# A change to a kernel

A Trainium2 kernel in raw Bass. Each change is traced through the code before it is run; then its result is given, and at the end why.

## The inputs

From the reference program:

~~~python
kernel_name = 'mk_xattn_ffn_d4_seqx_r8_e87ed3'
~~~

The reference program's inputs, by name, type and shape:

~~~text
x: float32 [8, 256, 128]
ctx_1024: float32 [8, 256, 128]
mask_BxS_bf1: bool [8, 256]
mask_BxS_ik0: int32 [8, 256]
mask_BxSxS2_ff0: float32 [8, 256, 256]
L0_xattn_W_q: float32 [128, 128]
L0_xattn_W_k: float32 [128, 128]
L0_xattn_W_v: float32 [128, 128]
L0_xattn_W_o: float32 [128, 128]
L0_ffn_w1: float32 [512, 128]
L0_ffn_b1: float32 [512]
L0_ffn_w2: float32 [128, 512]
L0_ffn_b2: float32 [128]
L1_xattn_wq: float32 [128, 128]
L1_xattn_wk: float32 [128, 128]
L1_xattn_wv: float32 [128, 128]
L1_xattn_wo: float32 [128, 128]
L1_xattn_bq: float32 [128]
L1_xattn_bk: float32 [128]
L1_xattn_bv: float32 [128]
L1_xattn_bo: float32 [128]
L1_ffn_w1: float32 [8, 128, 352]
L1_ffn_w3: float32 [8, 128, 352]
L1_ffn_w2: float32 [8, 352, 128]
L2_xattn_ln_g: float32 [128]
L2_xattn_ln_b: float32 [128]
L2_xattn_cln_g: float32 [128]
L2_xattn_cln_b: float32 [128]
L2_xattn_Wq: float32 [128, 1024]
L2_xattn_Wkv: float32 [128, 128]
L2_xattn_Wout: float32 [1024, 128]
L2_xattn_W1: float32 [128, 1024]
L2_xattn_W2: float32 [512, 128]
L2_ffn_centroids: float32 [8, 128]
L2_ffn_ln_g: float32 [8, 128]
L2_ffn_ln_b: float32 [8, 128]
L2_ffn_w1: float32 [8, 128, 512]
L2_ffn_b1: float32 [8, 512]
L2_ffn_w2: float32 [8, 512, 128]
L2_ffn_b2: float32 [8, 128]
L3_xattn_W_Q: float32 [128, 128]
L3_xattn_W_K: float32 [128, 128]
L3_xattn_W_V: float32 [128, 128]
L3_xattn_W_O: float32 [128, 128]
L3_ffn_W_router: float32 [128, 4]
L3_ffn_W1: float32 [4, 128, 512]
L3_ffn_b1: float32 [4, 512]
L3_ffn_Wo: float32 [512, 128]
L3_ffn_bo: float32 [128]
L3_ffn_ln_gamma: float32 [128]
L3_ffn_ln_beta: float32 [128]
~~~

## The kernel

This version passes the check below. Parts that the changes do not touch are left out, as marked.

~~~python
from contextlib import ExitStack
import concourse.bass as bass
from concourse import mybir
F32 = mybir.dt.float32
BF16 = mybir.dt.bfloat16
ALU = mybir.AluOpType
ACT = mybir.ActivationFunctionType
AX = mybir.AxisListType
P = 128
D = 128
NB = 8
S = 256
QT = S // P
NT = NB * QT
LN_EPS = 1e-5
# ... lines 16 to 24 left out
        self.x_all = ctx.enter_context(nc.sbuf_tensor("x_all", [P, NT, D], F32))
        self.ctxT = ctx.enter_context(nc.sbuf_tensor("ctxT", [P, NB * S], F32))
        self.ident = ctx.enter_context(nc.sbuf_tensor("ident", [P, P], F32))
        self.ident_bf = ctx.enter_context(nc.sbuf_tensor("ident_bf", [P, P], BF16))
        self.tri = ctx.enter_context(nc.sbuf_tensor("tri", [P, P], F32))
        self.ones = ctx.enter_context(nc.sbuf_tensor("ones", [P, P], F32))
        self.half = ctx.enter_context(nc.sbuf_tensor("half", [P, 4], F32))
        self.head8 = ctx.enter_context(nc.sbuf_tensor("head8", [P, 16], F32))
        self.head16 = ctx.enter_context(nc.sbuf_tensor("head16", [P, 8], F32))
# ... lines 34 to 37 left out
        self.xnT_all = ctx.enter_context(nc.sbuf_tensor("xnT_all", [P, NB * S], F32))
        self.cnT_all = ctx.enter_context(nc.sbuf_tensor("cnT_all", [P, NB * S], F32))
        self.y_all = ctx.enter_context(nc.sbuf_tensor("y_all", [P, NT, D], F32))
class Phase:
# ... lines 42 to 44 left out
    def sbuf(self, name, shape, dtype=F32):
        return self.ctx.enter_context(self.nc.sbuf_tensor(f"{self.name}_{name}", shape, dtype, align_bytes=64))
    def psum(self, name, shape, dtype=F32):
        return self.ctx.enter_context(self.nc.psum_tensor(f"{self.name}_{name}", shape, dtype))
# ... lines 49 to 54 left out
        sh.retired_ctx, sh.retired = self.sem_ctx, self.sems
# ... lines 56 to 85 left out
        ph = Phase(nc, ctx, "setup")
# ... lines 87 to 181 left out
def dve_layernorm(dve, src, out, stats, moments, stats_done, moments_done, rstd_done, normed, eps, b):
    dve_moments(dve, src, stats, moments, stats_done, moments_done, eps, b)
    dve_normalise(dve, src, out, moments, rstd_done, normed, b)
def pool_rstd(pool, sh, moments, moments_done, rstd_done, b):
    pool.wait_ge(moments_done, (QT + 1) * (b + 1))
    pool.tensor_tensor(moments[:, :, 3:4], moments[:, :, 2:3], sh.half[:, 0:QT].rearrange("p (q o) -> p q o", o=1),
                       ALU.pow).then_inc(rstd_done, 1)
# ... lines 189 to 196 left out
        self.rows = len(pairs) * width
# ... lines 198 to 228 left out
def phase_clipped_attention(nc, sh):
    H, DH, G, U = 16, 8, 4, 8
    STEPS = 4
    W = P // G
    with ExitStack() as ctx:
        ph = Phase(nc, ctx, "l0a")
        w_rows = ph.sbuf("w_rows", [P, 4, D])
        wT = ph.sbuf("wT", [P, 4, D])
        stats = ph.sbuf("stats", [P, QT, 6])
        moments = ph.sbuf("moments", [P, QT, 4])
        xn = ph.sbuf("xn", [P, QT, D])
        xnT = ph.sbuf("xnT", [P, S])
        ctx_now = ph.sbuf("ctx_now", [P, S])
        stacks = Stacks(ph, H, DH)
        v_one = ph.sbuf("v_one", [P, 2, QT, H, W])
        probs = ph.sbuf("probs", [P, 2, G, S])
        outT = ph.sbuf("outT", [P, G, S])
        inverse = ph.sbuf("inverse", [P, QT, H])
        mixed = ph.sbuf("mixed", [P, QT, H, DH])
        mixedT = ph.sbuf("mixedT", [P, S])
        scores = [ph.psum(f"scores{i}", [P, G, S]) for i in range(2)]
        out_sums = ph.psum("out_sums", [P, G, S])
        front_bank = ph.psum("front_bank", [P, 512])
        tail_bank = ph.psum("tail_bank", [P, 512])
# ... lines 253 to 259 left out
        def run(eng, front, unit, finish, tail):
            def one(b, par, first, more):
                for u in range(U):
                    unit(b, par, u, first)
                    if u < STEPS and more:
                        front(b + 1, 1 - par, False, u)
                    if 2 <= u < 2 + STEPS and not first:
                        tail(b - 1, 1 - par, u - 2)
            for step in range(STEPS):
                front(0, 0, True, step)
            one(0, 0, True, True)
            one(1, 1, False, True)
            with eng.Fori(2, NB - 2, 2) as b:
                one(b, 0, False, True)
                one(b + 1, 1, False, True)
            one(NB - 2, 0, False, True)
            one(NB - 1, 1, False, False)
            finish(NB - 1, 1)
            for step in range(STEPS):
                tail(NB - 1, 1, step)
        def nothing(*args):
            pass
# ... lines 282 to 285 left out
            def front(b, par, first, step):
                if step:
                    return
                if not first:
                    sp.wait_ge(stacks.stacked_ready, 16 * stacks.LOADS * b)
                    sp.sem_inc(stacks.free, 1)
                if not (isinstance(b, int) and b < 2):
                    sp.wait_ge(scored, U * (b - 1))
                    sp.sem_inc(stacks.free, 1)
                stacks.load(sp, b, par)
# ... lines 296 to 302 left out
            def front(b, par, first, step):
                if step:
                    return
                if not first:
                    pool.wait_ge(front_filled, 3 * b)
                pool.tensor_copy(ctx_now[:, :], sh.ctxT[:, bass.ds(b * S, S)]).then_inc(ctx_ready, 1)
                pool_rstd(pool, sh, moments, moments_done, rstd_done, b)
# ... lines 310 to 336 left out
            def value_products(b, par, u):
                g, t = u // 2, u % 2
                pe.wait_ge(clipped, U * b + u + 1)
                if u == 0:
                    pe.wait_ge(front_copied, 3 * b + 3)
                if u in (0, 4) and not (isinstance(b, int) and b == 0):
                    pe.wait_ge(out_copied, 2 * b - 1 + u // 4)
                for j in range(G):
                    last = pe.matmul(out_sums[W * j:W * (j + 1), g, :], v_one[:, par, t, G * g + j, :],
                                     probs[:, u % 2, j, :], start=(t == 0), stop=(t == QT - 1))
                last.then_inc(summed, 1)
# ... lines 348 to 393 left out
            def front(b, par, first, step):
                if step == 0:
                    return
                act.wait_ge(front_filled, 3 * b + step)
                if step == 1:
                    act.activation(xnT[:, :], front_bank[:, 0:S], ACT.Copy).then_inc(front_copied, 1)
                elif step == 2:
                    if not first:
                        act.wait_ge(stacks.split, 4 * b)
                    act.activation(stacks.exact[:, 0, :], front_bank[:, 0:S], ACT.Copy, scale=float(DH) ** -0.5)
                    act.activation(stacks.exact[:, 1, :], front_bank[:, S:2 * S], ACT.Copy).then_inc(front_copied, 1)
                else:
                    act.activation(v_one[:, par, :, :, 0:DH],
                                   front_bank[:, 0:S].rearrange("p (t h d) -> p t h d", t=QT, h=H), ACT.Copy).then_inc(front_copied, 1)
            def copy_out(b, half):
                act.wait_ge(summed, U * b + 4 * (half + 1))
                if not (isinstance(b, int) and b == 0):
                    act.wait_ge(tail_filled, 4 * b - 2)
                act.activation(outT[:, 2 * half:2 * half + 2, :], out_sums[:, 2 * half:2 * half + 2, :], ACT.Copy).then_inc(out_copied, 1)
# ... lines 413 to 424 left out
            def front(b, par, first, step):
                if step == 0:
                    if not first:
                        dve.wait_ge(front_filled, 3 * b - 2)
                    rows = [sh.x_all[:, bass.ds(b * QT + q, 1), :].rearrange("p o d -> p (o d)") for q in range(QT)]
                    dve_layernorm(dve, rows, [xn[:, q, :] for q in range(QT)], stats, moments, stats_done,
                                  moments_done, rstd_done, normed, LN_EPS, b)
                elif step == 2:
                    dve.wait_ge(front_copied, 3 * b + 2)
                    if not first:
                        dve.wait_ge(stacks.stored, 16 * b)
                    stacks.split_parts(dve, b)
# ... lines 437 to 482 left out
def phase_ternary_ffn(nc, sh):
    F = 512
    C = F // P
    STEPS = 2 + 2 * 11
    with ExitStack() as ctx:
        ph = Phase(nc, ctx, "l0f")
        step = ph.sem("step")
# ... lines 490 to 499 left out
        stats = ph.sbuf("stats", [P, QT, 6])
        moments = ph.sbuf("moments", [P, QT, 4])
        xn = ph.sbuf("xn", [P, QT, D])
# ... lines 503 to 589 left out
        def _(dve):
# ... lines 591 to 606 left out
            with dve.Fori(0, NB) as b:
                rows = [sh.x_all[:, bass.ds(b * QT + q, 1), :].rearrange("p o d -> p (o d)") for q in range(QT)]
# ... lines 609 to 632 left out
def phase_softmax_attention(nc, sh, multi_query):
    H, G, U = 16, 4, 8
    DH = 64 if multi_query else 8
    W = 64 if multi_query else 32
    C = H * W // P
    CU = C * QT // U
    FC = 5 if multi_query else 3
    after = ["F0", "F1", "F2", "F3", "F4", "T0", "", ""]
    FILLS = range(5) if multi_query else range(2, 5)
    with ExitStack() as ctx:
        ph = Phase(nc, ctx, "l2a" if multi_query else "l1a")
# ... lines 644 to 646 left out
        else:
            w_rows = ph.sbuf("w_rows", [P, 4, D])
            wo_rows = ph.sbuf("wo_rows", [P, H, W])
            wT = ph.sbuf("wT", [P, 3, D])
# ... lines 651 to 653 left out
            stats = ph.sbuf("stats", [P, QT, 6])
            moments = ph.sbuf("moments", [P, QT, 4])
            xn = ph.sbuf("xn", [P, QT, D])
            xnT = ph.sbuf("xnT", [P, S])
            stacks = Stacks(ph, H, DH)
        ctx_now = ph.sbuf("ctx_now", [P, S])
        if multi_query:
            qT = ph.sbuf("qT", [P, 2, C, S])
            kT = ph.sbuf("kT", [P, 2, S])
        wo = ph.sbuf("wo", [P, C, D])
        values = ph.sbuf("values", [P, 2, QT, 1 if multi_query else H, W])
# ... lines 665 to 667 left out
        probs = ph.sbuf("probs", [P, 4, G, S])
        sums = ph.sbuf("sums", [P, 4, G])
        inverse = ph.sbuf("inverse", [P, 4, G])
        probsT = ph.sbuf("probsT", [P, 2, G, QT, P])
        mixedT = ph.sbuf("mixedT", [P, 2, QT, C, P])
        scores = [ph.psum(f"scores{i}", [P, G, S]) for i in range(2)]
        turned = ph.psum("turned", [P, G, QT, P])
        out_sums = ph.psum("out_sums", [P, 512])
# ... lines 676 to 687 left out
        def run(eng, front, unit, finish, tail):
            def one(b, par, first, more):
                before = ("F", FC - 1, b) if isinstance(b, int) and b < 2 else ("T", b - 2)
                for u in range(U):
                    unit(b, par, u, first)
                    for name in after[u].split():
                        kind, k = name[0], int(name[1])
                        if kind == "F" and more:
                            front(b + 1, 1 - par, False, k, before)
                            if k in FILLS:
                                before = ("F", FILLS.index(k), b + 1)
                        if kind == "T" and not first:
                            tail(b - 1, 1 - par, before)
                            before = ("T", b - 1)
# ... lines 702 to 715 left out
        def behind(work, b, par, u, lag, first):
            if u >= lag:
                work(b, par, u - lag)
            elif not first:
                work(b - 1, 1 - par, U + u - lag)
# ... lines 721 to 726 left out
        def nothing(*args):
            pass
        @block.sync
        def _(sp):
            if multi_query:
# ... lines 732 to 736 left out
                def front(b, par, first, k, before):
                    if k:
                        return
                    if not first:
                        sp.wait_ge(mask_ready, 16 * b)
                    if not (isinstance(b, int) and b < 2):
                        sp.wait_ge(mask_used, b - 1)
                    sp.dma_start(mask[:, par, :, :], sh.dram["mask_BxSxS2_ff0"][bass.ds(b, 1), :, :]
                                 .rearrange("o (q p) k -> p (o q) k", p=P)).then_inc(mask_ready, 16)
            else:
# ... lines 747 to 755 left out
                def front(b, par, first, k, before):
                    if k:
                        return
                    if not first:
                        sp.wait_ge(stacks.stacked_ready, 16 * stacks.LOADS * b)
                        sp.sem_inc(stacks.free, 1)
                    if not (isinstance(b, int) and b < 2):
                        sp.wait_ge(scored, U * (b - 1))
                        sp.sem_inc(stacks.free, 1)
                    stacks.load(sp, b, par)
            run(sp, front, nothing, nothing, nothing)
        @block.gpsimd
        def _(pool):
# ... lines 769 to 775 left out
            def scale(b, par, u):
                pool.wait_ge(inverted, U * b + u + 1)
                buf = probs[:, u % 4, :, :]
                pool.tensor_tensor(buf, buf, inverse[:, u % 4, :].unsqueeze(2).to_broadcast([P, G, S]), ALU.mult).then_inc(scaled, 1)
            def front(b, par, first, k, before):
                if k:
                    return
                if not first:
                    pool.wait_ge(front_filled, FC * b)
                source = sh.cnT_all if multi_query else sh.ctxT
                pool.tensor_copy(ctx_now[:, :], source[:, bass.ds(b * S, S)]).then_inc(ctx_ready, 1)
                if not multi_query:
                    pool_rstd(pool, sh, moments, moments_done, rstd_done, b)
# ... lines 789 to 791 left out
        def _(pe):
# ... lines 793 to 805 left out
            def front(b, par, first, k, before):
# ... lines 807 to 843 left out
            def value_products(b, par, u):
# ... lines 845 to 857 left out
            def unit(b, par, u, first):
# ... lines 859 to 865 left out
                for j in range(G):
                    h = G * g + head_of(j)
                    if multi_query:
                        rows = slice(DH * (h % 2), DH * (h % 2 + 1))
# ... lines 870 to 877 left out
            def finish(b, par):
                value_products(b, par, U - 4)
                for u in range(U - 3, U):
                    turn(b, par, u)
                    value_products(b, par, u)
            def tail(b, par, before):
                wait_side_free(pe, before)
                pe.wait_ge(mixed_ready, U * (b + 1))
                for q in range(QT):
                    for c in range(C):
                        last = pe.matmul(side[:, D * q:D * (q + 1)], mixedT[:, par, q, c, :], wo[:, c, :],
                                         start=(c == 0), stop=(multi_query and c == C - 1))
                    if not multi_query:
                        last = pe.matmul(side[:, D * q:D * (q + 1)], sh.ones[0:1, :], bias_rows[:, 1, :], start=False, stop=True)
                last.then_inc(tail_filled, 1)
            run(pe, front, unit, finish, tail)
        @block.scalar
        def _(act):
# ... lines 896 to 905 left out
            def front(b, par, first, k, before):
# ... lines 907 to 933 left out
            def unit(b, par, u, first):
# ... lines 935 to 942 left out
            def finish(b, par):
                for u in range(U - 3, U):
                    copy_turned(b, par, u)
            run(act, front, unit, finish, nothing)
        @block.vector
        def _(dve):
            def front(b, par, first, k, before):
                if multi_query:
                    return
                rows = [sh.x_all[:, bass.ds(b * QT + q, 1), :].rearrange("p o d -> p (o d)") for q in range(QT)]
# ... lines 953 to 970 left out
            def copy_out(b, par, u):
                dve.wait_ge(summed, U * b + u + 1)
                g = u % 4
                dve.tensor_copy(mixedT[:, par, u // 4, CU * g:CU * (g + 1), :], out_view[:, :, :]).then_inc(mixed_ready, 1)
            def unit(b, par, u, first):
# ... lines 976 to 988 left out
            def finish(b, par):
                invert(b, par, U - 1)
                for u in range(U - 4, U):
                    copy_out(b, par, u)
            def tail(b, par, before):
                dve.wait_ge(tail_filled, b + 1)
                rows = sh.x_all[:, bass.ds(b * QT, QT), :]
                if multi_query:
                    dve.tensor_tensor(rows, rows, sh.y_all[:, bass.ds(b * QT, QT), :], ALU.add).then_inc(added, 1)
                    dve.wait_ge(added, b + 1)
                dve.tensor_tensor(rows, rows, side[:, 0:QT * D].rearrange("p (q d) -> p q d", q=QT), ALU.add).then_inc(tail_copied, 1)
            run(dve, front, unit, finish, tail)
        ph.retire(sh)
def phase_expert_ffn(nc, sh):
    E, F, T = 8, 352, 32
    CH = [(0, P), (P, P), (2 * P, F - 2 * P)]
    HALF = 4
    with ExitStack() as ctx:
        ph = Phase(nc, ctx, "l1f")
# ... lines 1008 to 1010 left out
        stats = ph.sbuf("stats", [P, QT, 6])
        moments = ph.sbuf("moments", [P, QT, 4])
        xn = ph.sbuf("xn", [P, QT, D])
# ... lines 1014 to 1041 left out
        def _(pe):
# ... lines 1043 to 1049 left out
            def down_products(u):
                e, half = units[u]
# ... lines 1052 to 1064 left out
            for u, (e, half) in enumerate(units):
                rows = x_expert[:, e, HALF * half:HALF * (half + 1), :].rearrange("p b t -> p (b t)")
# ... lines 1067 to 1093 left out
        def _(dve):
            with dve.Fori(0, NB) as b:
                rows = [sh.x_all[:, bass.ds(b * QT + q, 1), :].rearrange("p o d -> p (o d)") for q in range(QT)]
# ... lines 1097 to 1099 left out
            def add_down(u):
                e, half = units[u]
                dve.wait_ge(down_done, u + 1)
                at = T * (e % 4)
                for j in range(HALF):
                    b = HALF * half + j
                    rows = sh.x_all[at:at + T, QT * b + e // 4, :]
# ... lines 1107 to 1116 left out
def phase_multi_query_inputs(nc, sh):
    F = 512
    C = F // P
    with ExitStack() as ctx:
        ph = Phase(nc, ctx, "l2f")
# ... lines 1122 to 1125 left out
        stats = [ph.sbuf(f"stats{i}", [P, QT, 6]) for i in range(3)]
        moments = [ph.sbuf(f"moments{i}", [P, QT, 4]) for i in range(3)]
# ... lines 1128 to 1139 left out
        stats_done = [ph.sem(f"stats_done{i}") for i in range(3)]
        moments_done = [ph.sem(f"moments_done{i}") for i in range(3)]
        rstd_done = [ph.sem(f"rstd_done{i}") for i in range(3)]
        normed = [ph.sem(f"normed{i}") for i in range(3)]
# ... lines 1144 to 1199 left out
        def _(dve):
            dve.wait_ge(w_loaded, 112)
            with dve.Fori(0, NB) as b:
# ... lines 1203 to 1213 left out
                for j in range(2):
                    dve.tensor_tensor(scaled_rows[:, j, :, :], normed_rows[:, j, :, :],
                                      affine[:, 2 * j, :].unsqueeze(1).to_broadcast([P, QT, D]), ALU.mult).then_inc(scaled, 1)
# ... lines 1217 to 1221 left out
                for q in range(QT):
                    dve.wait_ge(silu_done, QT * b + q + 1)
                    dve.tensor_tensor(hidden[:, q, :], silu[:, q, :], up[:, q, 0, :], ALU.mult).then_inc(hidden_done, 1)
                dve.wait_ge(down_done, b + 1)
                dve.tensor_copy(sh.y_all[:, bass.ds(b * QT, QT), :], down[:, 0:QT * D].rearrange("p (q d) -> p q d", q=QT)).then_inc(y_done, 1)
        ph.retire(sh)
def phase_routed_ffn(nc, sh):
    E, F = 8, 512
    C = F // P
    STEPS = 10
    with ExitStack() as ctx:
        ph = Phase(nc, ctx, "l2r")
# ... lines 1234 to 1240 left out
        stats = [ph.sbuf(f"stats{i}", [P, QT, 6]) for i in range(2)]
        moments = [ph.sbuf(f"moments{i}", [P, QT, 4]) for i in range(2)]
        x_in = ph.sbuf("x_in", [P, QT, D])
        x_inT = ph.sbuf("x_inT", [P, QT, P])
        xn = ph.sbuf("xn", [P, QT, D])
        logits = ph.sbuf("logits", [P, QT, E])
        top = ph.sbuf("top", [P, QT])
        first = ph.sbuf("first", [P, QT])
# ... lines 1249 to 1262 left out
        stats_done = [ph.sem(f"stats_done{i}") for i in range(2)]
        moments_done = [ph.sem(f"moments_done{i}") for i in range(2)]
        rstd_done = [ph.sem(f"rstd_done{i}") for i in range(2)]
        normed = [ph.sem(f"normed{i}") for i in range(2)]
# ... lines 1267 to 1291 left out
        def _(pe):
            pe.wait_ge(w_loaded, 160)
            pe.transpose(small[:, 0:E], cent_rows[:, :], sh.ident[0:E, 0:E]).then_inc(cent_turned, 1)
            pe.wait_ge(cent_copied, 1)
            with pe.Fori(0, NB) as b:
# ... lines 1297 to 1299 left out
                last.then_inc(x_turned, 1)
                pe.wait_ge(x_copied, b + 1)
# ... lines 1302 to 1314 left out
                for q in range(QT):
                    pe.wait_ge(rows_ready, QT * b + q + 1)
                    for g in range(2):
                        if (q, g) != (0, 0):
                            pe.wait_ge(rows_copied, 2 * QT * b + 2 * q + g)
                        for j in range(4):
                            last = pe.transpose(turned[:, g, j, :], expert_rows[:, q, 4 * g + j, :], sh.ident[:, :])
# ... lines 1322 to 1329 left out
                    for c in range(C):
                        last = pe.transpose(turned[:, 0, c, :], relu[:, q, P * c:P * (c + 1)], sh.ident[:, :])
# ... lines 1332 to 1335 left out
                    for g in range(2):
                        for c in range(C):
                            last = pe.matmul(down[:, 4 * g:4 * g + 4, :], reluT[:, q, c, :], w2[:, c, 4 * g:4 * g + 4, :],
                                             start=(c == 0), stop=(c == C - 1))
                    last.then_inc(down_done, 1)
        @block.scalar
        def _(act):
            act.wait_ge(cent_turned, 1)
            act.activation(centT[:, :], small[:, 0:E], ACT.Copy).then_inc(cent_copied, 1)
            with act.Fori(0, NB) as b:
                act.wait_ge(x_turned, b + 1)
                act.activation(x_inT[:, :, :], small[:, 0:S].rearrange("p (q t) -> p q t", q=QT), ACT.Copy).then_inc(x_copied, 1)
# ... lines 1348 to 1351 left out
                act.activation(alpha[:, :, 0], top[:, :], ACT.Exp, scale=-1.0).then_inc(exp_done, 1)
# ... lines 1353 to 1361 left out
        def _(dve):
            with dve.Fori(0, NB) as b:
                n = Counter(STEPS)
                rows = [sh.x_all[:, bass.ds(b * QT + q, 1), :].rearrange("p o d -> p (o d)") for q in range(QT)]
                inner = [x_in[:, q, :] for q in range(QT)]
                dve_layernorm(dve, rows, inner, stats[0], moments[0], stats_done[0], moments_done[0], rstd_done[0], normed[0], LN_EPS, b)
                dve.wait_ge(normed[0], QT * (b + 1))
                dve_layernorm(dve, inner, [xn[:, q, :] for q in range(QT)], stats[1], moments[1], stats_done[1],
                              moments_done[1], rstd_done[1], normed[1], LN_EPS, b)
# ... lines 1371 to 1373 left out
                dve.wait_ge(exp_done, b + 1)
                dve.tensor_scalar(alpha[:, :, 1], alpha[:, :, 0], 1.0, None, ALU.add).then_inc(step, n.up())
                dve.wait_ge(step, n.all(b))
                dve.reciprocal(alpha[:, :, 2], alpha[:, :, 1]).then_inc(step, n.up())
                dve.wait_ge(gather_done, b + 1)
                dve.wait_ge(normed[1], QT * (b + 1))
                dve.tensor_tensor(xn[:, :, :], xn[:, :, :], gathered[:, :, 0, :], ALU.mult).then_inc(step, n.up())
                dve.wait_ge(step, n.all(b))
                dve.tensor_tensor(xn[:, :, :], xn[:, :, :], gathered[:, :, 1, :], ALU.add).then_inc(step, n.up())
                dve.wait_ge(step, n.all(b))
                for q in range(QT):
                    for e in range(E):
                        last = dve.tensor_scalar(expert_rows[:, q, e, :], xn[:, q, :], onehot[:, q, e:e + 1], None, ALU.mult)
                    last.then_inc(rows_ready, 1)
                for q in range(QT):
                    dve.wait_ge(down_done, QT * b + q + 1)
                    for e in range(E):
                        before = bias_out[:, D * q:D * (q + 1)] if e == 0 else y[:, q, :]
                        if e == 0:
                            dve.tensor_copy(y[:, q, :], before).then_inc(selected_step, 1)
                            dve.wait_ge(selected_step, (E + 1) * (QT * b + q) + 1)
                        dve.scalar_tensor_tensor(out=y[:, q, :], in0=down[:, e, :], scalar=onehot[:, q, e:e + 1],
                                                 in1=y[:, q, :], op0=ALU.mult, op1=ALU.add).then_inc(selected_step, 1)
                        dve.wait_ge(selected_step, (E + 1) * (QT * b + q) + e + 2)
                    dve.sem_inc(selected, 1)
                for q in range(QT):
                    dve.scalar_tensor_tensor(out=y[:, q, :], in0=y[:, q, :], scalar=alpha[:, q, 2:3],
                                             in1=x_in[:, q, :], op0=ALU.mult, op1=ALU.add).then_inc(y_done, 1)
                dve.wait_ge(y_done, (QT + 1) * b + QT)
                out_rows = sh.x_all[:, bass.ds(b * QT, QT), :]
                dve.tensor_tensor(out_rows, out_rows, y[:, :, :], ALU.add).then_inc(y_done, 1)
                dve.wait_ge(y_done, (QT + 1) * (b + 1))
                n.close()
# ... lines 1407 to 1460 stand in the diff
                sp.dma_start(w_rows[:, j, :], sh.dram["L3_xattn_" + n]).then_inc(w_loaded, 16)
# ... lines 1462 to 1595 stand in the diff
    C = F // P
    LN3_EPS = 1e-12
    STEPS = 6 + 2
    with ExitStack() as ctx:
        ph = Phase(nc, ctx, "l3f")
        router = ph.sbuf("router", [P, E])
        w1 = ph.sbuf("w1", [P, E, F])
        wo = ph.sbuf("wo", [P, C, D])
        bias1 = ph.sbuf("bias1", [E, F])
        bias_out = ph.sbuf("bias_out", [P, 3, D])
        stats = [ph.sbuf(f"stats{i}", [P, QT, 6]) for i in range(2)]
        moments = [ph.sbuf(f"moments{i}", [P, QT, 4]) for i in range(2)]
        x_in = ph.sbuf("x_in", [P, QT, D])
        x_inT = ph.sbuf("x_inT", [P, QT, P])
        logits = ph.sbuf("logits", [P, QT, E])
        top = ph.sbuf("top", [P, QT])
        first = ph.sbuf("first", [P, QT])
        onehot = ph.sbuf("onehot", [P, QT, E])
        onehotT = ph.sbuf("onehotT", [E, QT, P])
        expert_rows = ph.sbuf("expert_rows", [P, QT, E, D])
        expert_rowsT = ph.sbuf("expert_rowsT", [P, QT, E, P])
        gelu = ph.sbuf("gelu", [P, QT, F])
        geluT = ph.sbuf("geluT", [P, QT, C, P])
        y = ph.sbuf("y", [P, QT, D])
        yn = ph.sbuf("yn", [P, QT, D])
# ... lines 1621 to 1624 left out
        stats_done = [ph.sem(f"stats_done{i}") for i in range(2)]
        moments_done = [ph.sem(f"moments_done{i}") for i in range(2)]
        rstd_done = [ph.sem(f"rstd_done{i}") for i in range(2)]
        normed = [ph.sem(f"normed{i}") for i in range(2)]
        (w_loaded, step, x_turned, x_copied, logits_done, logits_copied, chosen, choice_turned, choice_copied,
         rows_ready, rows_turned, rows_copied, up_done, gelu_done, gelu_turned, gelu_copied, down_done,
         y_ready, stored) = [ph.sem(n) for n in (
             "w_loaded", "step", "x_turned", "x_copied", "logits_done", "logits_copied", "chosen", "choice_turned",
# ... lines 1633 to 1636 left out
        def _(sp):
            sp.dma_start(router[:, :], sh.dram["L3_ffn_W_router"]).then_inc(w_loaded, 16)
            sp.dma_start(bias1[:, :], sh.dram["L3_ffn_b1"]).then_inc(w_loaded, 16)
            for j, n in enumerate(("bo", "ln_gamma", "ln_beta")):
                sp.dma_start(bias_out[:, j, :], sh.dram["L3_ffn_" + n].rearrange("(o d) -> o d", o=1).to_broadcast([P, D])).then_inc(w_loaded, 16)
            sp.dma_start(w1[:, :, :], sh.dram["L3_ffn_W1"].rearrange("e d f -> d e f")).then_inc(w_loaded, 16)
            sp.dma_start(wo[:, :, :], sh.dram["L3_ffn_Wo"].rearrange("(c p) d -> p c d", p=P)).then_inc(w_loaded, 16)
        @block.gpsimd
        def _(pool):
            clear_retired(pool, sh)
            with pool.Fori(0, NB) as b:
                for i in range(2):
                    pool_rstd(pool, sh, moments[i], moments_done[i], rstd_done[i], b)
        @block.tensor
        def _(pe):
            pe.wait_ge(w_loaded, 112)
            with pe.Fori(0, NB) as b:
                pe.wait_ge(normed[0], QT * (b + 1))
                for q in range(QT):
                    last = pe.transpose(small[:, P * q:P * (q + 1)], x_in[:, q, :], sh.ident[:, :])
                last.then_inc(x_turned, 1)
                pe.wait_ge(x_copied, b + 1)
# ... lines 1659 to 1663 left out
                for q in range(QT):
                    last = pe.transpose(small[0:E, P * q:P * (q + 1)], onehot[:, q, :], sh.ident[:, :])
                last.then_inc(choice_turned, 1)
                pe.wait_ge(rows_ready, b + 1)
                for q in range(QT):
                    for e in range(E):
                        last = pe.transpose(turned[:, q, e, :], expert_rows[:, q, e, :], sh.ident[:, :])
# ... lines 1671 to 1677 left out
                for q in range(QT):
                    pe.wait_ge(gelu_done, QT * b + q + 1)
                    for c in range(C):
# ... lines 1681 to 1688 left out
        def _(act):
            with act.Fori(0, NB) as b:
                act.wait_ge(x_turned, b + 1)
                act.activation(x_inT[:, :, :], small[:, 0:S].rearrange("p (q t) -> p q t", q=QT), ACT.Copy).then_inc(x_copied, 1)
# ... lines 1693 to 1706 left out
        def _(dve):
            dve.wait_ge(w_loaded, 112)
            with dve.Fori(0, NB) as b:
                n = Counter(STEPS)
                rows = [sh.x_all[:, bass.ds(b * QT + q, 1), :].rearrange("p o d -> p (o d)") for q in range(QT)]
# ... lines 1712 to 1720 left out
                dve.tensor_tensor(y[:, :, :], x_in[:, :, :], bias_out[:, 0, :].unsqueeze(1).to_broadcast([P, QT, D]), ALU.add).then_inc(y_ready, 1)
                dve.wait_ge(down_done, b + 1)
                dve.wait_ge(y_ready, 3 * b + 1)
                dve.tensor_tensor(y[:, :, :], y[:, :, :], down[:, 0:QT * D].rearrange("p (q d) -> p q d", q=QT), ALU.add).then_inc(y_ready, 1)
# ... lines 1725 to 1728 left out
                dve.tensor_tensor(yn[:, :, :], yn[:, :, :], bias_out[:, 1, :].unsqueeze(1).to_broadcast([P, QT, D]), ALU.mult).then_inc(step, n.up())
                dve.wait_ge(step, n.all(b))
                dve.tensor_tensor(yn[:, :, :], yn[:, :, :], bias_out[:, 2, :].unsqueeze(1).to_broadcast([P, QT, D]), ALU.add).then_inc(step, n.up())
                dve.wait_ge(step, n.all(b))
                out_rows = sh.x_all[:, bass.ds(b * QT, QT), :]
                dve.tensor_tensor(out_rows, out_rows, yn[:, :, :], ALU.add).then_inc(y_ready, 1)
# ... lines 1735 to 1790 left out
def build(nc, dram, out):
    with ExitStack() as ctx:
        sh = Shared(nc, ctx, dram)
# ... lines 1794 to 1803 left out
        with ExitStack() as end:
# ... lines 1805 to 1807 left out
            def _(sp):
                sp.dma_start(out.rearrange("b (q p) d -> p (b q) d", p=P), sh.x_all[:, :, :]).then_inc(stored, 16)
# ... lines 1810 to 1826 left out
~~~

## The check

Each version is built for the chip and then run in the instruction-level simulator with its race detector on. The run must end, and the outputs must be finite and agree with the reference within bounds. A version can fail by a data race, a semaphore race, a deadlock, NaN or inf, wrong values, a read of memory that it has not written, or a refusal by the build. The simulator fills memory that was never written with NaN and refuses most reads of bytes that still belong to an earlier tile. The race detector takes semaphore waits and drains, with what follows from them, as order. Queue order serves between TensorE's matmuls and transposes, except in the row-tile case below; on another engine it does not order a compute instruction's write after an earlier compute instruction's read, whatever the distance. It also counts as data races, when nothing orders them, two engines on one PSUM bank and 32-partition quadrant, reads included; two matmuls from different row tiles of one tiling mode into one bank and quadrant; and two Pool instructions in which different Q7 cores both read or both write the same 16 partitions, the cores being counted from each operand's start partition. A wait on an engine's compute instruction covers its earlier compute instructions. Most reads of SBUF or PSUM bytes last written under another tensor's name are refused, padding included.

## Change 1, to the kernel above

~~~diff
--- before.py
+++ after.py
@@ -1407,54 +1407,65 @@
         ph.retire(sh)
 def phase_head_softmax_attention(nc, sh):
     H, DH, U = 8, 16, 4
+    G = 4
+    W = P // G
+    C = H // G
     with ExitStack() as ctx:
         ph = Phase(nc, ctx, "l3a")
         w_rows = ph.sbuf("w_rows", [P, 4, D])
-        wT = ph.sbuf("wT", [P, 4, D])
-        stats = ph.sbuf("stats", [P, QT, 6])
-        moments = ph.sbuf("moments", [P, QT, 4])
-        xn = ph.sbuf("xn", [P, QT, D])
-        xnT = ph.sbuf("xnT", [P, S])
-        qT = ph.sbuf("qT", [P, S])
+        wo_rows = ph.sbuf("wo_rows", [P, H, W])
+        wT = ph.sbuf("wT", [P, 3, D])
+        wo = ph.sbuf("wo", [P, C, D])
+        stats = ph.sbuf("stats", [P, NT, 6])
+        moments = ph.sbuf("moments", [P, NT, 4])
+        xn = ph.sbuf("xn", [P, NT, D])
         ctx_now = ph.sbuf("ctx_now", [P, S])
         q_head = ph.sbuf("q_head", [P, 2, H, S])
         kT = ph.sbuf("kT", [P, 2, S])
-        values = ph.sbuf("values", [P, 2, QT, H, DH])
+        values = ph.sbuf("values", [P, 2, QT, H, W])
         largest = ph.sbuf("largest", [P, 2, P])
         lowered = ph.sbuf("lowered", [P, 2, H, P])
-        probs = ph.sbuf("probs", [P, 2, H, P])
+        probs = ph.sbuf("probs", [P, 4, H, P])
         total = ph.sbuf("total", [P, 2, P])
-        inverse = ph.sbuf("inverse", [P, 2, P])
-        shares = ph.sbuf("shares", [P, 2, H, P])
-        mixed = ph.sbuf("mixed", [P, QT, D])
-        mixedT = ph.sbuf("mixedT", [P, S])
+        inverse = ph.sbuf("inverse", [P, P])
+        mixedT = ph.sbuf("mixedT", [P, 2, QT, C, P])
         scores = [ph.psum(f"scores{i}", [P, H, P]) for i in range(2)]
         out_sums = [ph.psum(f"out_sums{i}", [P, 512]) for i in range(QT)]
         front_bank = ph.psum("front_bank", [P, 512])
         tail_bank = ph.psum("tail_bank", [P, 512])
-        names = ["w_loaded", "w_turned", "w_copied", "stats_done", "moments_done", "rstd_done",
-                 "normed", "front_filled", "front_copied", "ctx_ready", "q_split", "scored", "exp_done",
-                 "max_ready", "lowered_ready", "totalled", "inverted", "shared", "summed", "mixed_ready", "tail_filled", "tail_copied"]
-        (w_loaded, w_turned, w_copied, stats_done, moments_done, rstd_done, normed, front_filled,
-         front_copied, ctx_ready, q_split, scored, exp_done, max_ready, lowered_ready, totalled, inverted, shared, summed, mixed_ready,
+        names = ["w_loaded", "padded", "w_turned", "w_copied", "stats_done", "moments_done", "rstd_done",
+                 "normed", "x_turned", "x_copied", "front_filled", "front_copied", "ctx_ready", "scored", "exp_done",
+                 "max_ready", "lowered_ready", "totalled", "inverted", "shared", "summed", "out_copied", "tail_filled", "tail_copied"]
+        (w_loaded, padded, w_turned, w_copied, stats_done, moments_done, rstd_done, normed, x_turned, x_copied, front_filled,
+         front_copied, ctx_ready, scored, exp_done, max_ready, lowered_ready, totalled, inverted, shared, summed, out_copied,
          tail_filled, tail_copied) = [ph.sem(n) for n in names]
         block = ctx.enter_context(nc.Block())
-        def batches(eng, front, unit, drain, tail):
-            front(0, 0, True)
+        def run(eng, front, unit, finish, tail):
             def one(b, par, first, more):
                 for u in range(U):
                     unit(b, par, u, first)
-                    if u == 1 and more:
-                        front(b + 1, 1 - par, False)
-                drain(b, par, first)
-                tail(b, par)
+                    if u < 2 and more:
+                        front(b + 1, 1 - par, False, u)
+                    if u == 3 and not first:
+                        tail(b - 1, 1 - par)
+            for step in range(2):
+                front(0, 0, True, step)
             one(0, 0, True, True)
-            one(1, 1, True, True)
+            one(1, 1, False, True)
             with eng.Fori(2, NB - 2, 2) as b:
                 one(b, 0, False, True)
                 one(b + 1, 1, False, True)
             one(NB - 2, 0, False, True)
             one(NB - 1, 1, False, False)
+            finish(NB - 1, 1)
+            tail(NB - 1, 1)
+        def behind(work, b, par, u, lag, first):
+            if u >= lag:
+                work(b, par, u - lag)
+            elif not first:
+                work(b - 1, 1 - par, U + u - lag)
+        def nothing(*args):
+            pass
         @block.sync
         def _(sp):
             for j, n in enumerate(("W_Q", "W_K", "W_V", "W_O")):
@@ -1462,134 +1473,165 @@
         @block.gpsimd
         def _(pool):
             clear_retired(pool, sh)
-            def front(b, par, first):
+            pool.memset(values[:, :, :, :, :], 0.0).then_inc(padded, 1)
+            pool.memset(wo_rows[:, :, :], 0.0).then_inc(padded, 1)
+            pool.wait_ge(moments_done, NT + 1)
+            pool.tensor_tensor(moments[:, :, 3:4], moments[:, :, 2:3],
+                               sh.half[:, 0:1].unsqueeze(2).to_broadcast([P, NT, 1]), ALU.pow).then_inc(rstd_done, 1)
+            pool.wait_ge(padded, 2)
+            pool.wait_ge(w_loaded, 64)
+            pool.tensor_copy(wo_rows[:, :, 0:DH], w_rows[:, 3, :].rearrange("p (h d) -> p h d", h=H)).then_inc(padded, 1)
+            def front(b, par, first, step):
+                if step:
+                    return
                 if not first:
-                    pool.wait_ge(front_filled, 3 * b)
+                    pool.wait_ge(front_filled, 2 * b)
                 pool.tensor_copy(ctx_now[:, :], sh.ctxT[:, bass.ds(b * S, S)]).then_inc(ctx_ready, 1)
-                pool_rstd(pool, sh, moments, moments_done, rstd_done, b)
-            def share(b, u):
+            def share(b, par, u):
+                pool.wait_ge(totalled, U * b + u + 1)
+                pool.tensor_tensor(inverse[:, :], sh.ones[:, :], total[:, u % 2, :], ALU.divide).then_inc(inverted, 1)
                 pool.wait_ge(inverted, U * b + u + 1)
-                if not (isinstance(b, int) and b == 0 and u < 2):
-                    pool.wait_ge(summed, U * b + u - 1)
-                pool.tensor_tensor(shares[:, u % 2, :, :], probs[:, u % 2, :, :],
-                                   inverse[:, u % 2, :].unsqueeze(1).to_broadcast([P, H, P]), ALU.mult).then_inc(shared, 1)
-            batches(pool, front, lambda b, par, u, first: share(b, u - 1) if u else None,
-                    lambda b, par, first: share(b, U - 1), lambda *a: None)
+                buf = probs[:, u, :, :]
+                pool.tensor_tensor(buf, buf, inverse[:, :].unsqueeze(1).to_broadcast([P, H, P]), ALU.mult).then_inc(shared, 1)
+            run(pool, front, lambda b, par, u, first: behind(share, b, par, u, 1, first),
+                lambda b, par: share(b, par, U - 1), nothing)
         @block.tensor
         def _(pe):
             pe.wait_ge(w_loaded, 64)
-            for j in range(4):
+            for j in range(3):
                 last = pe.transpose(front_bank[:, P * j:P * (j + 1)], w_rows[:, j, :], sh.ident[:, :])
             last.then_inc(w_turned, 1)
-            pe.wait_ge(w_copied, 1)
-            def front(b, par, first):
-                pe.wait_ge(normed, QT * (b + 1))
-                if not first:
-                    pe.wait_ge(front_copied, 3 * b)
-                for q in range(QT):
-                    last = pe.transpose(front_bank[:, P * q:P * (q + 1)], xn[:, q, :], sh.ident[:, :])
-                last.then_inc(front_filled, 1)
-                pe.wait_ge(front_copied, 3 * b + 1)
-                pe.wait_ge(ctx_ready, b + 1)
-                pe.matmul(front_bank[:, 0:S], wT[:, 0, :], xnT[:, :], start=True, stop=True)
-                pe.matmul(front_bank[:, S:2 * S], wT[:, 1, :], ctx_now[:, :], start=True, stop=True).then_inc(front_filled, 1)
-                pe.wait_ge(front_copied, 3 * b + 2)
-                for t in range(QT):
-                    last = pe.matmul(front_bank[:, D * t:D * (t + 1)], ctx_now[:, P * t:P * (t + 1)], wT[:, 2, :],
-                                     start=True, stop=True)
-                last.then_inc(front_filled, 1)
-            def value_products(b, par, u, first):
+            for g in range(NT // 4):
+                pe.wait_ge(normed, 4 * (g + 1))
+                if g >= 2:
+                    pe.wait_ge(x_copied, g - 1)
+                for j in range(4):
+                    last = pe.transpose(out_sums[g % 2][:, P * j:P * (j + 1)], xn[:, 4 * g + j, :], sh.ident[:, :])
+                last.then_inc(x_turned, 1)
+            pe.wait_ge(padded, 3)
+            for c in range(C):
+                last = pe.transpose(tail_bank[:, P * c:P * (c + 1)],
+                                    wo_rows[:, G * c:G * (c + 1), :].rearrange("p g d -> p (g d)"), sh.ident[:, :])
+            last.then_inc(w_turned, 1)
+            pe.wait_ge(w_copied, 2)
+            pe.wait_ge(x_copied, NT // 4)
+            def front(b, par, first, step):
+                if step == 0:
+                    pe.wait_ge(ctx_ready, b + 1)
+                    if not first:
+                        pe.wait_ge(front_copied, 2 * b)
+                    pe.matmul(front_bank[:, 0:S], wT[:, 0, :], sh.xnT_all[:, bass.ds(b * S, S)], start=True, stop=True)
+                    pe.matmul(front_bank[:, S:2 * S], wT[:, 1, :], ctx_now[:, :], start=True, stop=True).then_inc(front_filled, 1)
+                else:
+                    pe.wait_ge(front_copied, 2 * b + 1)
+                    for t in range(QT):
+                        last = pe.matmul(front_bank[:, D * t:D * (t + 1)], ctx_now[:, P * t:P * (t + 1)], wT[:, 2, :],
+                                         start=True, stop=True)
+                    last.then_inc(front_filled, 1)
+            def value_products(b, par, u):
                 q, t = u // 2, u % 2
                 pe.wait_ge(shared, U * b + u + 1)
-                if u == 0:
-                    pe.wait_ge(front_copied, 3 * b + 3)
-                    if not (isinstance(b, int) and b == 0):
-                        pe.wait_ge(mixed_ready, QT * b)
-                for h in range(H):
-                    last = pe.matmul(out_sums[q][:, DH * h:DH * (h + 1)], shares[:, u % 2, h, :], values[:, par, t, h, :],
-                                     start=(t == 0 and h == 0), stop=(t == QT - 1), skip_group_check=True)
+                if t == 0 and not (isinstance(b, int) and b == 0):
+                    pe.wait_ge(out_copied, QT * (b - 1) + q + 1)
+                for c in range(C):
+                    for j in range(G):
+                        last = pe.matmul(out_sums[q][W * j:W * (j + 1), P * c:P * (c + 1)], values[:, par, t, G * c + j, :],
+                                         probs[:, u, G * c + j, :], start=(t == 0 and c == 0), stop=(t == QT - 1), skip_group_check=True)
                 last.then_inc(summed, 1)
             def unit(b, par, u, first):
                 q, t = u // 2, u % 2
                 if u == 0:
-                    pe.wait_ge(q_split, b + 1)
-                if not (first and par == 0 and u < 2):
+                    pe.wait_ge(front_copied, 2 * (b + 1))
+                if not (first and u < 2):
                     pe.wait_ge(lowered_ready, U * b + u - 1)
                 for g in range(2):
                     last = pe.matmul(scores[u % 2][:, 4 * g:4 * g + 4, :], kT[:, par, P * t:P * (t + 1)],
                                      q_head[:, par, 4 * g:4 * g + 4, P * q:P * (q + 1)], start=True, stop=True)
                 last.then_inc(scored, 1)
-                if u:
-                    value_products(b, par, u - 1, first)
+                behind(value_products, b, par, u, 2, first)
+            def finish(b, par):
+                value_products(b, par, U - 2)
+                value_products(b, par, U - 1)
             def tail(b, par):
-                pe.wait_ge(mixed_ready, QT * (b + 1))
-                for q in range(QT):
-                    last = pe.transpose(tail_bank[:, P * q:P * (q + 1)],
-                                        mixed[:, q, :], sh.ident[:, :])
+                pe.wait_ge(out_copied, QT * (b + 1))
+                if not (isinstance(b, int) and b == 0):
+                    pe.wait_ge(tail_copied, b)
+                for q in range(QT):
+                    for c in range(C):
+                        last = pe.matmul(tail_bank[:, D * q:D * (q + 1)], mixedT[:, par, q, c, :], wo[:, c, :],
+                                         start=(c == 0), stop=(c == C - 1))
                 last.then_inc(tail_filled, 1)
-                pe.wait_ge(tail_copied, 2 * b + 1)
-                for q in range(QT):
-                    last = pe.matmul(tail_bank[:, D * q:D * (q + 1)], mixedT[:, P * q:P * (q + 1)], wT[:, 3, :],
-                                     start=True, stop=True)
-                last.then_inc(tail_filled, 1)
-            batches(pe, front, unit, lambda b, par, first: value_products(b, par, U - 1, first), tail)
+            run(pe, front, unit, finish, tail)
         @block.scalar
         def _(act):
             act.wait_ge(w_turned, 1)
-            act.activation(wT[:, :, :], front_bank[:, :].rearrange("p (j d) -> p j d", j=4), ACT.Copy).then_inc(w_copied, 1)
-            def front(b, par, first):
-                act.wait_ge(front_filled, 3 * b + 1)
-                act.activation(xnT[:, :], front_bank[:, 0:S], ACT.Copy).then_inc(front_copied, 1)
-                act.wait_ge(front_filled, 3 * b + 2)
-                act.activation(qT[:, :], front_bank[:, 0:S], ACT.Copy, scale=float(DH) ** -0.5)
-                act.activation(kT[:, par, :], front_bank[:, S:2 * S], ACT.Copy).then_inc(front_copied, 1)
-                act.wait_ge(front_filled, 3 * b + 3)
-                act.activation(values[:, par, :, :, :],
-                               front_bank[:, 0:S].rearrange("p (t h d) -> p t h d", t=QT, h=H), ACT.Copy).then_inc(front_copied, 1)
+            act.activation(wT[:, :, :], front_bank[:, 0:3 * P].rearrange("p (j d) -> p j d", j=3), ACT.Copy).then_inc(w_copied, 1)
+            for g in range(NT // 4):
+                act.wait_ge(x_turned, g + 1)
+                act.activation(sh.xnT_all[:, 4 * P * g:4 * P * (g + 1)], out_sums[g % 2][:, :], ACT.Copy).then_inc(x_copied, 1)
+            act.wait_ge(w_turned, 2)
+            act.activation(wo[:, :, :], tail_bank[:, 0:C * P].rearrange("p (c d) -> p c d", c=C), ACT.Copy).then_inc(w_copied, 1)
+            act.wait_ge(padded, 2)
+            def front(b, par, first, step):
+                act.wait_ge(front_filled, 2 * b + step + 1)
+                if step == 0:
+                    for h in range(H):
+                        act.activation(q_head[:, par, h, :], front_bank[:, 0:S], ACT.Copy, scale=sh.head16[:, h:h + 1])
+                    act.activation(kT[:, par, :], front_bank[:, S:2 * S], ACT.Copy, scale=float(DH) ** -0.5).then_inc(front_copied, 1)
+                else:
+                    act.activation(values[:, par, :, :, 0:DH],
+                                   front_bank[:, 0:S].rearrange("p (t h d) -> p t h d", t=QT, h=H), ACT.Copy).then_inc(front_copied, 1)
+            def copy_out(b, par, u):
+                if u % 2 == 0:
+                    return
+                act.wait_ge(summed, U * b + u + 1)
+                if not (isinstance(b, int) and b < 2):
+                    act.wait_ge(tail_filled, b - 1)
+                act.activation(mixedT[:, par, u // 2, :, :], out_sums[u // 2][:, 0:C * P].rearrange("p (c q) -> p c q", c=C),
+                               ACT.Copy).then_inc(out_copied, 1)
             def unit(b, par, u, first):
                 act.wait_ge(lowered_ready, U * b + u + 1)
-                if not (first and par == 0 and u < 2):
-                    act.wait_ge(shared, U * b + u - 1)
-                act.activation(probs[:, u % 2, :, :], lowered[:, u % 2, :, :], ACT.Exp).then_inc(exp_done, 1)
-            batches(act, front, unit, lambda *a: None, lambda *a: None)
+                if not first:
+                    act.wait_ge(summed, U * b + u - 3)
+                act.activation(probs[:, u, :, :], lowered[:, u % 2, :, :], ACT.Exp).then_inc(exp_done, 1)
+                behind(copy_out, b, par, u, 3, first)
+            def finish(b, par):
+                copy_out(b, par, 1)
+                copy_out(b, par, 3)
+            run(act, front, unit, finish, nothing)
         @block.vector
         def _(dve):
-            def front(b, par, first):
-                if not first:
-                    dve.wait_ge(front_filled, 3 * b - 2)
-                rows = [sh.x_all[:, bass.ds(b * QT + q, 1), :].rearrange("p o d -> p (o d)") for q in range(QT)]
-                dve_layernorm(dve, rows, [xn[:, q, :] for q in range(QT)], stats, moments, stats_done,
-                              moments_done, rstd_done, normed, LN_EPS, b)
-                dve.wait_ge(front_copied, 3 * b + 2)
-                for h in range(H):
-                    last = dve.tensor_scalar(q_head[:, par, h, :], qT[:, :], sh.head16[:, h:h + 1], None, ALU.mult)
-                last.then_inc(q_split, 1)
-            def sum_heads(b, u):
+            for n in range(NT):
+                dve.bn_stats(stats[:, n, :], sh.x_all[:, n, :]).then_inc(stats_done, 1)
+            dve.wait_ge(stats_done, NT)
+            for n in range(NT):
+                dve.bn_aggr(moments[:, n, 0:2], stats[:, n, :]).then_inc(moments_done, 1)
+            dve.wait_ge(moments_done, NT)
+            dve.tensor_scalar(moments[:, :, 2:3], moments[:, :, 1:2], LN_EPS, None, ALU.add).then_inc(moments_done, 1)
+            dve.wait_ge(rstd_done, 1)
+            for n in range(NT):
+                dve.tensor_scalar(xn[:, n, :], sh.x_all[:, n, :], moments[:, n, 0:1], moments[:, n, 3:4],
+                                  ALU.subtract, ALU.mult).then_inc(normed, 1)
+            def sum_heads(b, par, u):
                 dve.wait_ge(exp_done, U * b + u + 1)
-                dve.tensor_reduce(total[:, u % 2, :], probs[:, u % 2, :, :].rearrange("p h q -> p q h"), AX.X, ALU.add).then_inc(totalled, 1)
-                dve.wait_ge(totalled, U * b + u + 1)
-                dve.reciprocal(inverse[:, u % 2, :], total[:, u % 2, :]).then_inc(inverted, 1)
+                if not (isinstance(b, int) and b == 0 and u < 2):
+                    dve.wait_ge(shared, U * b + u - 1)
+                dve.tensor_reduce(total[:, u % 2, :], probs[:, u, :, :].rearrange("p h q -> p q h"), AX.X, ALU.add).then_inc(totalled, 1)
             def unit(b, par, u, first):
                 dve.wait_ge(scored, U * b + u + 1)
                 dve.tensor_reduce(largest[:, u % 2, :], scores[u % 2][:, :, :].rearrange("p h q -> p q h"), AX.X, ALU.max).then_inc(max_ready, 1)
                 dve.wait_ge(max_ready, U * b + u + 1)
-                if not (first and par == 0 and u < 2):
+                if not (first and u < 2):
                     dve.wait_ge(exp_done, U * b + u - 1)
                 dve.tensor_tensor(lowered[:, u % 2, :, :], scores[u % 2][:, :, :],
                                   largest[:, u % 2, :].unsqueeze(1).to_broadcast([P, H, P]), ALU.subtract).then_inc(lowered_ready, 1)
-                if u:
-                    sum_heads(b, u - 1)
+                behind(sum_heads, b, par, u, 1, first)
             def tail(b, par):
-                dve.wait_ge(summed, U * (b + 1))
-                for q in range(QT):
-                    dve.tensor_copy(mixed[:, q, :], out_sums[q][:, 0:D]).then_inc(mixed_ready, 1)
-                dve.wait_ge(tail_filled, 2 * b + 1)
-                dve.tensor_copy(mixedT[:, :], tail_bank[:, 0:S]).then_inc(tail_copied, 1)
-                dve.wait_ge(tail_filled, 2 * b + 2)
+                dve.wait_ge(tail_filled, b + 1)
                 rows = sh.x_all[:, bass.ds(b * QT, QT), :]
                 dve.tensor_tensor(rows, rows, tail_bank[:, 0:S].rearrange("p (q d) -> p q d", q=QT),
                                   ALU.add).then_inc(tail_copied, 1)
-            batches(dve, front, unit, lambda b, par, first: sum_heads(b, U - 1), tail)
+            run(dve, nothing, unit, lambda b, par: sum_heads(b, par, U - 1), tail)
         ph.retire(sh)
 def phase_hard_expert_ffn(nc, sh):
     E, F = 4, 512
~~~

### Trace

1. The diff in order.
 - Constants G=4, W=32, C=2. wo_rows, wT (3 blocks), wo, whole-input stats/moments/xn, values padded to W, probs with 4 slots, one inverse, mixedT with 2 parities. xnT, qT, shares and mixed go.
 - Semaphores padded, x_turned, x_copied, out_copied come; q_split and mixed_ready go.
 - `run`: front in two steps, tail of b-1 at u==3, finish.
 - Pool: memsets, one rstd for 16 tiles, wo_rows copy, ctx_now, divide, in-place scaling of probs.
 - PE: weight turns, xn turns through out_sums, wo turns through tail_bank, front, column-tiled value products, tail.
 - ACT: copies, q_head by head16, copy_out, exp.
 - DVE: layernorm up front, sum_heads, tail.

2. Shapes. wo_rows[:, 4c:4c+4, :] is [128,128]; its turn puts row 32j+d of head 4c+j on partition 32j+d, zeros on d≥16. out_sums[q][32j:32j+32, 128c:128c+128] takes values [128 keys, 32] as stationary and probs [128 keys, 128 queries] as moving. mixedT [128, 2, 128] is then stationary against wo[:, c, :]. Scores put keys on partitions and (h, query) in the free axis. The maximum over heads is per key and query, as before. Softmax over heads, then shares, fits the old meaning. W_O was transposed as a whole before; the padded form transposes the same columns h*16+d, so wo rows match.

3. Scale. Old qT carried DH^-0.5 and q_head the head mask. Now q_head = q·head16 and kT = k·0.25, so the product is the same. head16 is [P,8], a per-partition pointer for activation Copy; values of head16 are as in the DVE form before.

4. PSUM has 8 banks: each scores tensor [128,8,128] fp32 is 4096 bytes, two banks; two of them use four, out_sums two, front and tail one each. Total 8, unchanged.

5. Can first_mm clear another group's bits? In value_products, t==0: c=0, j=0..3 start at quadrants j separately; each clears its own quadrant of the bank. Then c=1 without start finds bits clear on columns 128..255 and overwrites. t==1 accumulates. The Trainium skill on PSUM states that clearing is per bank × quadrant. The leftover bits from the xn turns into out_sums are cleared by those starts. Order c outer, j inner: start on (c=0,j) precedes (c=1,j). All four outputs use full 128 rows, so these are column tiles, not row tiles.

6. PE prologue. w turns into front_bank; xn turns g=0,1 need normed 4, 8; g=2 waits x_copied 1, g=3 waits 2. ACT waits w_turned 1, then x_turned 1..4, then w_turned 2. PE waits padded 3 before the second w turn. Pool reaches padded 3 after rstd (moments_done 17: NT bn_aggr plus one) and w_loaded 64, and padded 2. DVE needs only rstd_done. No circle: DVE stats → Pool rstd → DVE normed → PE → ACT. w_copied 2 comes from two ACT increments in order.
 Could w_turned or padded be a semaphore race? padded: two Pool memsets, then a copy after wait 2. ACT waits padded ≥ 2, which only both memsets can meet before the copy; the copy can also raise it, yet follows the wait for 2. moments_done: DVE waits 16, then the add makes 17.
 `dve.wait_ge(rstd_done, 1)` orders column 3; columns 0 come from awaited bn_aggr. stats_done is awaited. xn tiles each have one writer.

7. x_all reads: earlier phases wrote it; the retired phase boundary was used by the earlier layernorm as well. DVE tail of batch b writes x_all[b rows] after the layernorm read it on DVE. Queue order does not order a write after an earlier read on DVE. The normed increments must reach DVE: DVE's tail waits tail_filled, which follows from PE, which waited normed 16. Closed by that chain. sh.xnT_all is written by ACT here; was it written earlier by phase_multi_query_inputs and read in l2a by PE? That phase retired with a Block end, so the order is the same kind as x_all. Each ACT copy covers 512 columns; PE waits x_copied 4. Column layout: tile n at 128n, batch b at 256b. Matches.

8. Front. ctx_now: Pool b waits front_filled 2b, i.e. both steps of batch b-1, which read ctx_now. PE step 0 waits ctx_ready b+1 and front_copied 2b; step 1 waits front_copied 2b+1, then overwrites front_bank. ACT step s waits 2b+s+1. First: front_bank is free of the w turn after w_copied 2. Good. ACT's first front_bank read is also after its own wT copy.
 Deadlock on the order? PE one(0): unit 0 waits front_copied 2, given by ACT front(0) steps 0 and 1, both before ACT unit 0. Then PE front(1, step 0) after unit 0; ACT front(1, step 0) after ACT unit 0, needing lowered_ready 1 from DVE, needing scored 1. It flows. PE front(1, step 1) after unit 1 waits front_copied 3, which ACT gives after its unit 0. Pool ctx copy(1) follows Pool unit 0, empty at first; in later trips it is share(b-1, 3), needing totalled 4b, i.e. DVE sum_heads(b-1,3) in DVE unit(b,0) after lowering b,0. PE unit (b,0) has been issued already. Flows.

9. q_head/kT parity slots: ACT front(b+1) at u=0 of b writes slot of b-1, read by PE scores of b-1 to scored 4b. ACT unit(b,0) waited lowered_ready 4b+1, which followed scored 4b+1. Closed. values slot par of b+1: last read by value_products(b-1, 3), at PE unit(b,1). ACT front(b+1, step 1) comes after ACT unit(b,1), whose waits are lowered_ready 4b+2, summed 4b+u-3 = 4b-2. The read of (b-1,3) is summed 4b. Does front_filled supply it? Front step 1 waits front_filled 2(b+1)+2, from PE front(b+1, step 1) issued after unit(b,1), which ran value_products(b-1, U+1-2=3) first. A wait covers earlier TensorE instructions, so closed. For b=1, value_products(0,3) is in unit(1,1); front(2, step 1) follows it.

10. probs slot u: exp(b,u) waits summed 4b+u-3, the value product of (b-1,u) is number 4(b-1)+u+1 = 4b+u-3. Exact. PE issues (b-1,u): u=0,1 in unit(b-1,2..3); u=2 in unit(b,0), u=3 in unit(b,1). PE unit(b,2) needs lowered_ready 4b+1, fine. For exp(b,2): value product (b-1,2), needs share of it, no dependence on exp(b,2).
 `first` is True only for b=0, so exp(1,u) waits. At b=0 slots are fresh.
 Does exp (write) also follow Pool and DVE reads? summed implies shared, implies totalled.

11. lowered slot u%2: DVE waits exp_done 4b+u-1, i.e. exp (b,u-2). largest: the reduce of u rewrites slot u%2 read by tensor_tensor two units back; needs order with that DVE read. scored 4b+u+1 came after PE waited lowered_ready 4b+u-1, which is that instruction's increment. Closed. The PE guard `not (first and u < 2)` applies also to b=1, u=0: lowered_ready 3. Good.

12. total[u%2]: reduce waits shared 4b+u-1, i.e. the share of u-2, whose divide read total. inverse is single: divide(u) rewrites what the multiply of share(u-1) read on the Pool queue, and for u > 0 the two Pool instructions stand next to each other but for `pool.wait_ge(totalled, U * b + u + 1)`. What supplies that the multiply (u-1) has finished? totalled(u) follows DVE's wait on shared 4b+u-1, which is the multiply of u-2, not u-1. Global numbers: share k raises shared to k+1. For k=1 DVE waits nothing on shared (b=0, u<2), so divide(1) follows only totalled 2 (from exp 1). Multiply(0) may still be reading inverse.

13. Test of other routes for step 12. For k=2 in batch 0, DVE waits shared 1, covering multiply(0) only, while multiply(1) is the reader. Middle trip b=4, u=2: reader multiply index 17 gives shared 18; DVE waited 4·4+2-1=17, one short. exp(b,u) waits summed 4b+u-3=15, older still. Pool's own `pool.wait_ge(inverted, ...)` orders the divide before its multiply, not the multiply before the next divide. Pool front's wait at b=4 for batch 5 is on front_filled 10, raised by PE after unit(3 or 4 of the front chain), and value_products lag two; it names no later share than those, and it stands after only one of four shares. Nothing orders the write. The check says queue order outside TensorE does not order a write after an earlier read, and the Trainium skill on GPSIMD says completion does not hold back the next Pool instruction.

14. Remaining places. out_sums: PE t==0 waits out_copied 2(b-1)+q+1, exact. mixedT slot: copy_out for b waits tail_filled b-1, the tail of b-2, exact. tail_bank: PE waits tail_copied b; DVE raises one per batch. Pool ALU.divide of SBUF tensors is decided by the builder; sh.ones is fp32 [P,P], and pow is accepted there already.

15. Forecast: the dependencies across engines count out correctly, but the single inverse buffer is rewritten by the next Pool divide with no wait on the previous multiply, from the second share on. That is certain on every schedule for the detector and comes ahead of any value check, so a data race is expected.

Verdict before the run: it fails with a data race (chance of passing: 12 in 100).

### Result

The version was refused by the build.

~~~text
AssertionError: tensor_tensor on nc.gpsimd: divide with in0 dt.float32, in1 dt.float32 and out dt.float32 has no Pool-engine datapath: with a floating-point out the Pool engine runs only pow, or add, subtract and mult on floating-point inputs (neuron-cc: NCC_IBIR766 "the Pool engine only supports pow/add/subtract/mult for float TensorTensor", or NCC_IXCG966 / NCC_IXCG083 when in0 is a 32- or 64-bit integer); use nc.vector.tensor_tensor
  line 1446, in one: unit(b, par, u, first)
  line 1496, in <lambda>: run(pool, front, lambda b, par, u, first: behind(share, b, par, u, 1, first),
  line 1464, in behind: work(b, par, u - lag)
  line 1492, in share: pool.tensor_tensor(inverse[:, :], sh.ones[:, :], total[:, u % 2, :], ALU.divide).then_inc(inverted, 1)
~~~

## Trying a fix

The build refuses the `ALU.divide` in `share`, line 1492: by the message, a Pool `tensor_tensor` with a floating-point output runs only pow, or add, subtract and mult on floating-point inputs. Change 1 set this off by moving the reciprocal from DVE's `sum_heads` to Pool; step 14 had left it to the builder. The refusal hides the race of steps 12 and 13: divide k+1 rewrites the one `inverse` buffer without a wait for multiply k. A repair can form the reciprocal on an engine that has it and keep two live inverses apart. DVE already has `total` and waits `shared` at 4b+u-1, which is multiply u-2. With `inverse` in two slots, that wait frees the slot of u, so the reciprocal belongs there, after a wait on `totalled`. The in-place multiply stays on Pool.

~~~diff
--- before.py
+++ after.py
@@ -1428,5 +1428,5 @@
         probs = ph.sbuf("probs", [P, 4, H, P])
         total = ph.sbuf("total", [P, 2, P])
-        inverse = ph.sbuf("inverse", [P, P])
+        inverse = ph.sbuf("inverse", [P, 2, P])
         mixedT = ph.sbuf("mixedT", [P, 2, QT, C, P])
         scores = [ph.psum(f"scores{i}", [P, H, P]) for i in range(2)]
@@ -1489,9 +1489,7 @@
                 pool.tensor_copy(ctx_now[:, :], sh.ctxT[:, bass.ds(b * S, S)]).then_inc(ctx_ready, 1)
             def share(b, par, u):
-                pool.wait_ge(totalled, U * b + u + 1)
-                pool.tensor_tensor(inverse[:, :], sh.ones[:, :], total[:, u % 2, :], ALU.divide).then_inc(inverted, 1)
                 pool.wait_ge(inverted, U * b + u + 1)
                 buf = probs[:, u, :, :]
-                pool.tensor_tensor(buf, buf, inverse[:, :].unsqueeze(1).to_broadcast([P, H, P]), ALU.mult).then_inc(shared, 1)
+                pool.tensor_tensor(buf, buf, inverse[:, u % 2, :].unsqueeze(1).to_broadcast([P, H, P]), ALU.mult).then_inc(shared, 1)
             run(pool, front, lambda b, par, u, first: behind(share, b, par, u, 1, first),
                 lambda b, par: share(b, par, U - 1), nothing)
@@ -1618,4 +1616,6 @@
                     dve.wait_ge(shared, U * b + u - 1)
                 dve.tensor_reduce(total[:, u % 2, :], probs[:, u, :, :].rearrange("p h q -> p q h"), AX.X, ALU.add).then_inc(totalled, 1)
+                dve.wait_ge(totalled, U * b + u + 1)
+                dve.reciprocal(inverse[:, u % 2, :], total[:, u % 2, :]).then_inc(inverted, 1)
             def unit(b, par, u, first):
                 dve.wait_ge(scored, U * b + u + 1)
~~~

No divide is left on Pool. `inverted` follows the reduce, so Pool scales `probs` only after DVE has read it, and `shared` at 4b+u-1 frees both the `total` and the `inverse` slot. The new wait is on DVE's own preceding instruction, so it closes no circle. The second slot costs 512 bytes per partition. The remaining risk is a fault later in the rewritten phase, such as the pointer scale of `q_head` or the column-tiled groups. Chance of passing: 77 in 100.

The patched version passed the check.

The run confirms that the patched version builds and passes; it was not run on a chip. The patch cures the fault: no divide is left on Pool. It gives up the move of the reciprocal to Pool and the single `inverse` buffer, while the in-place scaling stays. The refusal came before any race check, and the second slot was not run alone, so its need rests on the stated rules.

## Why change 1 failed

The deciding rule comes from the builder: the list of Pool operations for a floating-point output has no divide, and `inverse`, `ones` and `total` are all F32. The build stops while the Pool stream is traced, so no order or data is checked. Before the change, `dve.reciprocal` formed the inverse on DVE, and Pool did only a multiply there.

On a chip. The build refuses this version, so no program exists and nothing reaches a chip.

The trace in hindsight. Step 14 went wrong. It says "Pool ALU.divide of SBUF tensors is decided by the builder; sh.ones is fp32 [P,P], and pow is accepted there already." It left to the builder whether divide is legal there without weighing it, and took pow's acceptance as support. The printed code gave a warning: the other printed Pool `tensor_tensor` calls use only `ALU.pow` and `ALU.mult`, and the removed line did the reciprocal on `dve`.

Step 15 forecast a data race as certain, which the run did not bear out: it overlooked that a build refusal comes before the race check.

The race of steps 12 and 13 is sound by the stated rules but was not run. Its counts hold: before divide 18 the known count of `shared` is 17, while multiply 17, the reader of the single `inverse`, raises it to 18. The patched version lacks this fault: `inverse` has two slots, and the wait `dve.wait_ge(shared, U * b + u - 1)` in `sum_heads`, which stands before the reciprocal, covers the multiply two shares back.

To carry over. When a change moves arithmetic to Pool, check each `tensor_tensor` operation and its dtypes against what that engine runs: by the message, a floating-point output allows only pow, or add, subtract and mult on floating-point inputs. One accepted operation such as `ALU.pow` says nothing for `ALU.divide`.
